# A change to a kernel

A Trainium2 kernel in Tile. Each change is traced through the code before it is run; then its result is given, and at the end why.

## The reference

~~~python
import numpy as np
import jax
import jax.numpy as jnp
def _softmax(x, axis=-1):
    return jax.nn.softmax(x, axis=axis)
def _gelu(x):
    return jax.nn.gelu(x, approximate=True)
def _silu(x):
    return jax.nn.silu(x)
def _sigmoid(x):
    return jax.nn.sigmoid(x)
def _layernorm(x, axis=-1, eps=1e-5):
    m = jnp.mean(x, axis=axis, keepdims=True)
    v = jnp.var(x, axis=axis, keepdims=True)
    return (x - m) / jnp.sqrt(v + eps)
def _scatter_add(tgt, idx, src, axis=0):
    return tgt.at[idx].add(src)
def _segment_sum(src, seg, n):
    return jax.ops.segment_sum(src, seg, n)
kernel_name = 'mk_adj_preln_d2_adj_512_aa432c'
def setup_inputs(seed: int = 0):
    np.random.seed(seed)
    _w = jnp.asarray
    def _rec_inputs():
        import jax
        import jax.numpy as jnp
        _gk = jax.random.key(seed)
        x = -0.0003929 + 0.9999 * jax.random.normal(jax.random.fold_in(_gk, 1), (32, 512, 512), jnp.float32)
        _w = (1.0 + jnp.arange(512, dtype=jnp.float32)) ** -0.5
        _w = _w / _w.mean()
        _pij = jnp.clip(0.03125 * _w[:, None] * _w[None, :], 0.0, 1.0)
        _a = jax.random.uniform(jax.random.fold_in(_gk, 2), (32, 512, 512)) < _pij
        _a = jnp.logical_or(_a, jnp.eye(512, dtype=bool))
        _af = _a.astype(jnp.float32)
        _af = _af * jax.random.uniform(jax.random.fold_in(_gk, 3), (32, 512, 512), jnp.float32, 0.05, 1)
        adj = _af
        _nm = jnp.ones((32, 512), dtype=bool)
        nodemask = jnp.where(_nm, 1.0, 0.0).astype(jnp.float32)
        return x, adj, nodemask
    x, adj, nodemask = _rec_inputs()
    def _L0_gnn_setup():
        import jax, jax.numpy as jnp
        import numpy as np
        EPS = 1e-06
        key = jax.random.key(seed)
        k1, k2, k3 = jax.random.split(key, 3)
        B, N, F, O = (8, 4096, 512, 512)
        x = jax.random.normal(k1, (B, N, F), dtype=jnp.float32)
        adj = jax.random.uniform(k2, (B, N, N), dtype=jnp.float32)
        W = jax.random.normal(k3, (O, 2 * F), dtype=jnp.float32) * (1.0 / np.sqrt(2 * F))
        return {'x': x, 'adj': adj, 'W': W}
    _L0_gnn_all = _L0_gnn_setup()
    _L0_gnn_in = {k: v for k, v in _L0_gnn_all.items() if k in ('W', )}
    del _L0_gnn_all
    def _L1_gnn_setup():
        import jax, jax.numpy as jnp
        import numpy as np
        B, N, IN_DIM, ATT_DIM = (2, 8192, 512, 512)
        key = jax.random.key(seed)
        k1, k2, k3, k4 = jax.random.split(key, 4)
        X = jax.random.normal(k1, (B, N, IN_DIM), dtype=jnp.float32)
        adj = jax.random.uniform(k2, (B, N, N), dtype=jnp.float32)
        mask = jnp.ones((B, N), dtype=jnp.float32)
        Wqk = jax.random.normal(k3, (IN_DIM, 2 * ATT_DIM), dtype=jnp.float32) / np.sqrt(IN_DIM)
        Wv = jax.random.normal(k4, (IN_DIM, IN_DIM), dtype=jnp.float32) / np.sqrt(IN_DIM)
        return {'X': X, 'adj': adj, 'mask': mask, 'Wqk': Wqk, 'Wv': Wv}
    _L1_gnn_all = _L1_gnn_setup()
    _L1_gnn_in = {k: v for k, v in _L1_gnn_all.items() if k in ('Wqk', 'Wv', )}
    del _L1_gnn_all
    return {
        "x": x,
        "adj": adj,
        "nodemask": nodemask,
        "L0_gnn_W": _L0_gnn_in["W"],
        "L1_gnn_Wqk": _L1_gnn_in["Wqk"],
        "L1_gnn_Wv": _L1_gnn_in["Wv"],
    }
def reference(x, adj, nodemask, L0_gnn_W, L1_gnn_Wqk, L1_gnn_Wv):
    import jax
    import jax.numpy as jnp
    def _L0_gnn_ref(x, adj, W):
        import jax, jax.numpy as jnp
        import numpy as np
        EPS = 1e-06
        deg = jnp.sum(adj, axis=-1, keepdims=True)
        agg = jnp.einsum('bij,bjf->bif', adj, x) / jnp.maximum(deg, EPS)
        cat = jnp.concatenate([x, agg], axis=2)
        out = jnp.einsum('bnf,of->bno', cat, W)
        return jax.nn.relu(out)
    def _L1_gnn_ref(X, adj, mask, Wqk, Wv):
        import jax, jax.numpy as jnp
        import numpy as np
        B, N, IN_DIM, ATT_DIM = (2, 8192, 512, 512)
        qk = X @ Wqk
        q, k = jnp.split(qk, 2, axis=-1)
        v = X @ Wv
        att_dim = q.shape[-1]
        inv_scale = 1.0 / jnp.sqrt(jnp.float32(att_dim))
        k_m = k * mask[:, :, None]
        agg = jnp.einsum('bij,bjd->bid', adj, k_m)
        w = inv_scale * mask * jnp.einsum('bid,bid->bi', q, agg)
        L = jax.nn.softmax(w, axis=1)[:, :, None] * v
        return L
    h = jnp.maximum(_layernorm(x, axis=-1), 0.0)
    x = x + _L0_gnn_ref(h, adj, L0_gnn_W)
    h = jnp.maximum(_layernorm(x, axis=-1), 0.0)
    x = x + _L1_gnn_ref(h, adj, nodemask, L1_gnn_Wqk, L1_gnn_Wv)
    return x
~~~

## The kernel

This version passes the check below. Parts that the changes do not touch are left out, as marked.

~~~python
import math
from contextlib import ExitStack
import concourse.bass as bass
import concourse.tile as tile
from concourse import mybir
from concourse.bass import ts
from concourse.masks import make_identity
from concourse._compat import with_exitstack
from concourse.bass_isa import ReduceOp
F32 = mybir.dt.float32
AF = mybir.ActivationFunctionType
ALU = mybir.AluOpType
AX = mybir.AxisListType
P = 128
DEG_EPS = 1e-6
LN_EPS = 1e-5
@with_exitstack
def kernel_body(
    ctx: ExitStack,
    tc: tile.TileContext,
    x: bass.AP,
    adj: bass.AP,
    nodemask: bass.AP,
    w0: bass.AP,
    wqk: bass.AP,
    wv: bass.AP,
    out: bass.AP,
):
    nc = tc.nc
    B, N, F = x.shape
    C = N // P
    H = F // 2
    Q = 4
    R = 32
    assert N == F == 512 and w0.shape[0] == F and wv.shape[1] == F and B > 3
    scale = 1.0 / math.sqrt(wqk.shape[1] // 2)
    const = ctx.enter_context(tc.tile_pool(name="const", bufs=1))
    big = ctx.enter_context(tc.tile_pool(name="big", bufs=1))
    small = ctx.enter_context(tc.tile_pool(name="small", bufs=2))
    dram = ctx.enter_context(tc.tile_pool(name="dram", bufs=2, space=bass.MemoryType.DRAM))
    ps_m = ctx.enter_context(tc.tile_pool(name="ps_m", bufs=8, space=bass.MemoryType.PSUM))
    LEFT = {1: 0, 2: 1, 3: 2, 4: 3, 5: 4, 6: 5, 7: 6}
    RIGHT = {1: 0, 2: 2, 3: 3, 4: 1, 5: 4, 6: 5, 7: 6}
    LEFT_IN = {1: 0, 2: 2, 3: 1, 4: 3, 5: 4, 6: 5, 7: 6}
    PLACE = {2: 0, 3: 1, 4: 2, 7: 3, 1: 4, 6: 5, 5: 6}
    AT = {p: j for j, p in PLACE.items()}
    ORDER = [1, 2, 6, 5, 7, 3, 4]
    def slots(tag, bufs, name, pool=None):
        return (pool or big).tile([P, 7, 2, H], F32, tag=tag, bufs=bufs, name=name)
    def block(name):
        return big.tile([P, 2, H], F32, tag="tmp", bufs=4, name=name)
    def mm_tile(name):
        return ps_m.tile([P, 2, H], F32, tag="m", name=name)
    def add(o, a, b, on=None):
        (on or nc.vector).tensor_tensor(o, a, b, op=ALU.add)
    def sub(o, a, b, on=None):
        (on or nc.vector).tensor_tensor(o, a, b, op=ALU.subtract)
    def copy(o, i):
        nc.scalar.activation(o, i, AF.Copy)
    def left_sums(s, on=None):
        return [
            lambda: add(s(4), s(2), s(3), on), lambda: sub(s(6), s(0), s(2), on),
            lambda: sub(s(5), s(4), s(0), on), lambda: sub(s(2), s(1), s(5), on),
        ]
    def right_sums(s, on=None):
        return [
            lambda: sub(s(4), s(1), s(0), on), lambda: sub(s(6), s(3), s(1), on),
            lambda: sub(s(5), s(3), s(4), on), lambda: sub(s(1), s(2), s(5), on),
        ]
    def of(t):
        return lambda i: t[:, i]
    def product(name, terms, place, finish):
        def m(k, p, first):
            n = 0
            for lt, rt in terms:
                right = rt(k)
                for rc in range(2):
                    for dk in range(2):
                        nc.tensor.matmul(
                            p[:, rc, :],
                            lt[:, LEFT[k], dk, ts(rc, P)],
                            right[:, dk, :],
                            start=first and n == 0,
                            stop=True,
                            skip_group_check=True,
                        )
                        n += 1
                yield
        pp = mm_tile(f"pp_{name}")
        yield from m(1, pp, True)
        c11 = place(0, 0)
        copy(c11, pp)
        pr = mm_tile(f"pr_{name}")
        yield from m(2, pr, True)
        finish(0, 0, c11, pr, c11)
        yield from m(6, pp, False)
        c12 = place(0, 1)
        copy(c12, pp)
        pq = mm_tile(f"pq_{name}")
        yield from m(5, pq, True)
        m5 = block(f"m5_{name}")
        copy(m5, pq)
        yield from m(7, pp, False)
        c22 = place(1, 1)
        copy(c22, pp)
        finish(1, 1, c22, m5, c22)
        yield from m(3, pq, False)
        finish(0, 1, c12, pq, c12)
        yield from m(4, pp, False)
        finish(1, 0, None, pp, None)
    def right(t):
        return lambda k: t[:, RIGHT[k]]
    def run(phase, n, plan):
        for i in range(n):
            if phase is not None:
                next(phase)
            for f in plan.get(i, []):
                f()
        if phase is not None:
            assert next(phase, "end") == "end"
    class Later:
        def __init__(self, tiles, c):
            self.tiles, self.c = tiles, c
        def __getitem__(self, k):
            return self.tiles[self.c][k]
    class Plan(dict):
        def at(self, n, f, *args):
            self.setdefault(n, []).append(lambda: f(*args))
    def by_rows(src):
        t = src.rearrange("(q c r) f -> q r c f", q=Q, c=C)
        return [t[q] for q in range(Q)]
    def load_rows(t, src):
        for q, rows in enumerate(by_rows(src)):
            nc.sync.dma_start(out=t[q * R:(q + 1) * R, :, :], in_=rows)
    def half_tile(name):
        return big.tile([P, 2, 512], F32, tag="n", bufs=2, name=name)
    def half_rows(t, src, h):
        for q, rows in enumerate(by_rows(src)):
            nc.sync.dma_start(out=t[q * R:(q + 1) * R, :, :], in_=rows[:, 2 * h:2 * h + 2, :])
    def exchange(src, name, t=None):
        if t is None:
            t = big.tile([P, 8, P], F32, tag="s", bufs=2, name=name)
        for q in range(Q):
            nc.sync.dma_start(out=t[q * R:(q + 1) * R, :, :], in_=src[:, :, ts(q, P)].rearrange("k r j -> r k j"))
        return t
    mhalf = const.tile([P, C], F32, name="mhalf")
    nc.vector.memset(mhalf, -0.5)
    X, AT_, DEG, W, Y, H1M, H1T, U, TV = ({} for _ in range(9))
    def xu_tile(name):
        return big.tile([P, C * 512], F32, tag="xu", bufs=2, name=name)
    def room_x(b):
        t = xu_tile(f"xu_{b}")
        X[b] = t.rearrange("p (c f) -> p c f", c=C)
        U[b] = t.rearrange("p (k i f) -> p k i f", k=4, i=2)
    def load_x(b):
        room_x(b)
        load_rows(X[b], x[b])
    def norm_tiles(name):
        k = name[0]
        mv = small.tile([P, C, 2], F32, tag=f"mv{k}", name=f"mv{name}")
        rstd = small.tile([P, C], F32, tag=f"rstd{k}", name=f"rstd{name}")
        nmr = small.tile([P, C], F32, tag=f"nmr{k}", name=f"nmr{name}")
        return mv, rstd, nmr
    def statistics(src, t, c, name):
        st = small.tile([P, 6], F32, tag="st", bufs=4, name=f"st{name}_{c}")
        nc.vector.bn_stats(st, src)
        nc.vector.bn_aggr(t[0][:, c, :], st)
    def variance(t, a=0, b=C):
        mv, rstd, nmr = t
        nc.vector.tensor_scalar(rstd[:, a:b], mv[:, a:b, 1], LN_EPS, None, op0=ALU.add)
        nc.gpsimd.tensor_tensor(rstd[:, a:b], rstd[:, a:b], mhalf[:, a:b], op=ALU.pow)
    def shift(t, a=0, b=C):
        mv, rstd, nmr = t
        nc.vector.scalar_tensor_tensor(
            nmr[:, a:b], mv[:, a:b, 0], -1.0, rstd[:, a:b], op0=ALU.mult, op1=ALU.mult
        )
    def normalize(o, i, t, c):
        nc.scalar.activation(o, i, AF.Relu, scale=t[1][:, c:c + 1], bias=t[2][:, c:c + 1])
    def scratch(tag, name):
        return dram.tile([C, P, 512], F32, tag=tag, name=name)
    def halves(d):
        return d.rearrange("(h c) (q r) j -> h (c q) r j", h=2, q=Q)
    class Turned:
        def __init__(self, tag, b):
            self.d = scratch(f"d{tag}", f"d{tag}_{b}")
            self.tag, self.b = tag, b
            self.s = {}
        def read(self, h):
            self.s[h] = exchange(halves(self.d)[h], f"s{self.tag}_{self.b}_{h}")
        def turn(self, h, dst):
            o = dst[:, 2 * h:2 * h + 2, :, :].rearrange("p a b (k r) -> p k (a b) r", r=R)
            nc.vector.transpose(o, self.s.pop(h).rearrange("p k (c r) -> p k c r", r=R))
        def turn_slot(self, h, a, slot):
            o = slot.rearrange("p (b k r) -> p k b r", b=2, r=R)
            nc.vector.transpose(o, self.s[h][:, :, ts(a, 2 * R)].rearrange("p k (c r) -> p k c r", r=R))
    class FrontH:
        def __init__(self, b):
            self.b = b
            self.to = Turned("hT", b)
            self.t = norm_tiles(f"0_{b}")
            self.n = {}
        def load(self, h, t=None):
            self.n[h] = half_tile(f"n_{self.b}_{h}") if t is None else t
            half_rows(self.n[h], x[self.b], h)
        def stats(self, c):
            statistics(self.n[c // 2][:, c % 2, :], self.t, c, f"0_{self.b}")
        def write(self, c):
            v = self.n[c // 2][:, c % 2, :]
            normalize(v, v, self.t, c)
            nc.sync.dma_start(out=self.to.d[c], in_=v)
        def turn(self, h):
            self.to.turn(h, hT)
        def sums(self, i):
            left_sums(of(hT))[i]()
    class FrontA:
        def __init__(self, b):
            self.b = b
            self.to = Turned("aT", b)
            DEG[b] = small.tile([P, C], F32, tag="deg", bufs=4, name=f"deg_{b}")
            self.rdeg = small.tile([P, C], F32, tag="rdeg", name=f"rdeg_{b}")
            self.n = {}
        def load(self, h):
            self.n[h] = half_tile(f"a_{self.b}_{h}")
            half_rows(self.n[h], adj[self.b], h)
        def sum(self, c):
            v = self.n[c // 2][:, c % 2, :]
            nc.scalar.activation(v, v, AF.Copy, accum_out=DEG[self.b][:, c:c + 1])
        def degrees(self, h):
            v = DEG[self.b][:, 2 * h:2 * h + 2]
            nc.vector.tensor_scalar(v, v, DEG_EPS, None, op0=ALU.max)
            nc.vector.reciprocal(self.rdeg[:, 2 * h:2 * h + 2], v)
        def factor(self):
            W[self.b] = small.tile([P, C], F32, tag="wd", bufs=3, name=f"wd_{self.b}")
            nc.gpsimd.tensor_tensor(W[self.b], DEG[self.b], mraw[:, :, self.b], op=ALU.mult)
        def write(self, c):
            v = self.n[c // 2][:, c % 2, :]
            nc.scalar.activation(v, v, AF.Copy, scale=self.rdeg[:, c:c + 1])
            nc.sync.dma_start(out=self.to.d[c], in_=v)
        def turn(self, h):
            if h == 0:
                AT_[self.b] = slots("aT", 1, f"aT_{self.b}")
            self.to.turn(h, AT_[self.b])
        def sums(self, i):
            left_sums(of(AT_[self.b]))[i]()
    class FrontH1:
        def __init__(self, b):
            self.b = b
            self.to = Turned("h1T", b)
            self.t = norm_tiles(f"1_{b}")
            self.x1 = dram.tile([P, 2048], F32, tag="dx1", name=f"dx1_{b}")
        def stats(self, c):
            statistics(X[self.b][:, c, :], self.t, c, f"1_{self.b}")
        def keep(self):
            nc.sync.dma_start(out=self.x1, in_=X[self.b].rearrange("p c f -> p (c f)"))
        def rows(self, c):
            return H1M[self.b][:, 2 * (c // 2):2 * (c // 2) + 2, c % 2, :]
        def write(self, c):
            if c == 0:
                H1M[self.b] = slots("yh", 1, f"h1m_{self.b}")
            normalize(self.rows(c), X[self.b][:, c, :].rearrange("p (a f) -> p a f", a=2), self.t, c)
            nc.sync.dma_start(out=self.to.d[c].rearrange("p (a f) -> p a f", a=2), in_=self.rows(c))
        def mask(self, c):
            nc.scalar.activation(self.rows(c), self.rows(c), AF.Copy, scale=mraw[:, c, self.b:self.b + 1])
        def masked_sums(self, i):
            right_sums(of(H1M[self.b]))[i]()
        def turn(self, h):
            if h == 0:
                H1T[self.b] = big.tile([P, 7, 7, P], F32, tag="h1T", bufs=1, name=f"h1T_{self.b}")
            for a in range(2):
                self.to.turn_slot(h, a, H1T[self.b][:, 2 * h + a, 0:4, :].rearrange("p i f -> p (i f)"))
        def sums(self, i):
            left_sums(lambda s: H1T[self.b][:, s, 0:4, :])[i]()
        def inner_sums(self, i, a, b, s4=None):
            swap = {0: 0, 1: 2, 2: 1, 3: 3, 4: 4, 5: 5, 6: 6}
            s = lambda n: H1T[self.b][:, a:b, swap[n], :]
            if i == 3 and s4 is not None:
                sub(s4[:, a:b, :], s(1), s(5))
            else:
                left_sums(s)[i]()
    class Stream:
        def __init__(self):
            self.d = dram.tile([7, P, 2, H], F32, tag="dw1", bufs=1, name="dw1")
            self.tiles = []
            self.n = 0
        def load(self):
            k = ORDER[self.n % 7]
            t = big.tile([P, 2, H], F32, tag="w1", bufs=4, name=f"w1_{self.n}")
            nc.sync.dma_start(out=t, in_=self.d[RIGHT[k]])
            self.tiles.append((k, t))
            self.n += 1
        def take(self, k):
            want, t = self.tiles.pop(0)
            assert want == k
            return t
    def into(t):
        def finish(r, c, o, p, s):
            if s is None:
                copy(t[:, 2 * r + c, :, :], p)
            else:
                add(o, p, s)
        return (lambda r, c: t[:, 2 * r + c, :, :]), finish
    def layer0_y(b):
        y = Y[b] = slots("yh", 1, f"y_{b}")
        return product(f"y_{b}", [(hT, right(w2R))], *into(y))
    def layer0_out(b, w1):
        def place(r, c):
            return block(f"o_{b}_{r}{c}")
        def finish(r, c, o, p, s):
            dst = X[b][:, 2 * r:2 * r + 2, ts(c, H)]
            if s is not None:
                add(o, p, s)
                p = o
            nc.vector.scalar_tensor_tensor(dst, p, 0.0, dst, op0=ALU.max, op1=ALU.add)
        return product(f"o_{b}", [(hT, w1), (AT_[b], right(Y[b]))], place, finish)
    def layer1_u(b):
        return product(f"u_{b}", [(AT_[b], right(H1M[b]))], *into(U[b]))
    def layer1_tv(b):
        t = TV[b] = tv
        left = H1T[b]
        def m(k, banks, first):
            for half in ((2, 1), (3, 0)):
                for n in half:
                    if first:
                        banks[n] = mm_tile(f"ptv_{b}_{k}_{n}")
                    for i, p in enumerate(range(2 * n, min(2 * n + 2, 7))):
                        j = AT[p]
                        nc.tensor.matmul(
                            banks[n][:, :, ts(i, P)],
                            left[:, LEFT[k], LEFT_IN[j], :],
                            mvR[:, RIGHT[k], RIGHT[j], :, :],
                            start=first and i == 0,
                            stop=True,
                            skip_group_check=True,
                        )
                yield half
        def part(o, n):
            first = [0, 4, 8, 10][n] + (2 if n < 2 else 3) * (o % 2)
            return t[:, o // 2, :, first:first + min(2, 7 - 2 * n), :].rearrange("p w b f -> p w (b f)")
        def parts(k, banks, first, use):
            for half in m(k, banks, first):
                yield
                for n in half:
                    use(n, banks[n][:, :, 0:P * min(2, 7 - 2 * n)])
        def keep(o):
            return lambda n, p: copy(part(o, n), p)
        def plus(o):
            return lambda n, p: add(part(o, n), p, part(o, n))
        pp, pr, pq, m5 = {}, {}, {}, {}
        def keep5(n, p):
            m5[n] = block(f"m5_tv_{b}_{n}")[:, :, 0:P * min(2, 7 - 2 * n)]
            copy(m5[n], p)
        yield from parts(1, pp, True, keep(0))
        yield from parts(2, pr, True, plus(0))
        yield from parts(6, pp, False, keep(1))
        yield from parts(5, pq, True, keep5)
        yield from parts(7, pp, False, lambda n, p: add(part(3, n), p, m5[n]))
        yield from parts(3, pq, False, plus(1))
        yield from parts(4, pp, False, keep(2))
    def layer1_one(b, which, held=None):
        t = TV[b] = tv
        left = H1T[b]
        def m(k, banks, first):
            for n in range(2):
                if first:
                    banks[n] = mm_tile(f"pw_{which}_{b}_{k}_{n}").rearrange("p a f -> p (a f)")
                for i, p in enumerate(range(4 * n, min(4 * n + 4, 7))):
                    j = AT[p]
                    s = LEFT[k]
                    nc.tensor.matmul(
                        banks[n][:, ts(i, P)],
                        held[:, s, :] if held is not None and j == 3 else left[:, s, LEFT_IN[j], :],
                        mvR[:, RIGHT[k], RIGHT[j], which, :],
                        start=first and i == 0,
                        stop=True,
                        skip_group_check=True,
                    )
                yield n
        def part(o, n):
            rows = t[:, o // 2, which]
            if n == 0:
                return rows[:, 0:8, :].rearrange("p (n c i) f -> p n c i f", n=2, c=2)[:, :, o % 2]
            return rows[:, 8 + 3 * (o % 2):11 + 3 * (o % 2), :]
        def like(n, p):
            if n == 0:
                return p.rearrange("p (n i f) -> p n i f", n=2, i=2)
            return p[:, 0:3 * P].rearrange("p (i f) -> p i f", f=P)
        def parts(k, banks, first, use):
            for n in m(k, banks, first):
                yield
                use(n, like(n, banks[n]))
        def keep(o):
            return lambda n, p: copy(part(o, n), p)
        def plus(o):
            return lambda n, p: add(part(o, n), p, part(o, n))
        pp, pr, pq, m5 = {}, {}, {}, {}
        def keep5(n, p):
            m5[n] = like(n, block(f"m5_w_{which}_{b}_{n}").rearrange("p a f -> p (a f)"))
            copy(m5[n], p)
        yield from parts(1, pp, True, keep(0))
        yield from parts(2, pr, True, plus(0))
        yield from parts(6, pp, False, keep(1))
        yield from parts(5, pq, True, keep5)
        yield from parts(7, pp, False, lambda n, p: add(part(3, n), p, m5[n]))
        yield from parts(3, pq, False, plus(1))
        yield from parts(4, pp, False, keep(2))
    def layer1_v(b, blocks):
        def finish(r, c, o, p, s):
            if s is not None:
                add(o, p, s)
                p = o
            blocks[r, c] = p
        lt = H1T[b][:, :, 0:4, :].rearrange("p s (d r) f -> p s d (r f)", d=2)
        def rt(k):
            return mvR[:, RIGHT[k], 0:4, 1, :].rearrange("p (d e) f -> p d e f", d=2)
        return product(f"v_{b}", [(lt, rt)], lambda r, c: block(f"v_{b}_{r}{c}"), finish)
    class Post:
        def __init__(self, b, f1):
            self.b, self.f1 = b, f1
            self.acc = small.tile([P, C], F32, tag="acc", name=f"acc_{b}")
            self.w = small.tile([P, C], F32, tag="w", name=f"w_{b}")
            self.e = small.tile([P, C], F32, tag="e", name=f"e_{b}")
            self.sm = small.tile([P, C], F32, tag="sm", name=f"sm_{b}")
            for n in ("top", "gtop", "ntop", "es", "gs", "rs"):
                setattr(self, n, small.tile([P, 1], F32, tag=n, name=f"{n}_{b}"))
            self.n = {}
        def recombine(self, i, rows, which, on=None):
            def s(j):
                p = PLACE[j]
                first, step = (4 + p, 3) if p >= 4 else (4 * (p // 2) + p % 2, 2)
                t = TV[self.b][:, :, which, first:first + step + 1:step, :]
                return t if rows is None else t[:, rows]
            o, x1, x2 = [(2, 1, 2), (1, 1, 6), (5, 1, 5), (3, 5, 3), (6, 1, 7), (7, 5, 7), (4, 6, 4)][i]
            add(s(o), s(x1), s(x2), on)
        def row(self, c, which):
            return TV[self.b][:, c // 2, which, 4 * (c % 2):4 * (c % 2) + 4, :].rearrange("p i f -> p (i f)")
        def dot(self, c):
            v = self.row(c, 0).rearrange("p (a f) -> p a f", a=2)
            u = U[self.b][:, 2 * (c // 2):2 * (c // 2) + 2, c % 2, :]
            nc.vector.scalar_tensor_tensor(
                v, v, 1.0, u, op0=ALU.mult, op1=ALU.mult, accum_out=self.acc[:, c:c + 1]
            )
        def scores(self):
            nc.vector.tensor_tensor(self.w, self.acc, W[self.b], op=ALU.mult)
            nc.vector.tensor_reduce(self.top, self.w, AX.X, ALU.max)
        def maximum(self):
            nc.gpsimd.partition_all_reduce(self.gtop, self.top, channels=P, reduce_op=ReduceOp.max)
        def shift(self):
            nc.vector.tensor_scalar(self.ntop, self.gtop, -1.0, None, op0=ALU.mult)
        def exponents(self):
            nc.scalar.activation(self.e, self.w, AF.Exp, bias=self.ntop)
        def row_sum(self):
            nc.vector.tensor_reduce(self.es, self.e, AX.X, ALU.add)
            nc.gpsimd.partition_all_reduce(self.gs, self.es, channels=P, reduce_op=ReduceOp.add)
        def weights(self):
            nc.vector.reciprocal(self.rs, self.gs)
            nc.vector.tensor_scalar(self.sm, self.e, self.rs, None, op0=ALU.mult)
        def apply(self, c):
            v = self.row(c, 1)
            nc.scalar.activation(v, v, AF.Copy, scale=self.sm[:, c:c + 1])
        def half(self, h):
            return TV[self.b][:, h, 1, 0:8, :].rearrange("p i f -> p (i f)")
        def add_x1(self, h):
            nc.gpsimd.dma_start(out=self.half(h), in_=self.f1.x1[:, ts(h, 1024)], accum_op=ALU.add)
        def load_x1(self):
            self.o = xu_tile(f"out_{self.b}").rearrange("p (c f) -> p c f", c=C)
            nc.sync.dma_start(out=self.o.rearrange("p c f -> p (c f)"), in_=self.f1.x1)
        def finish(self, r, c):
            v = self.blocks[r, c]
            for a in range(2):
                o = self.o[:, 2 * r + a, ts(c, H)]
                nc.vector.scalar_tensor_tensor(
                    o, v[:, a, :], self.sm[:, 2 * r + a:2 * r + a + 1], o, op0=ALU.mult, op1=ALU.add
                )
        def store_block(self, r, c):
            for q, dst in enumerate(by_rows(out[self.b])):
                (nc.scalar if q % 2 else nc.sync).dma_start(
                    out=dst[:, 2 * r:2 * r + 2, ts(c, H)], in_=self.o[q * R:(q + 1) * R, 2 * r:2 * r + 2, ts(c, H)]
                )
        def store(self, h):
            v = self.half(h).rearrange("p (c f) -> p c f", c=2)
            for q, dst in enumerate(by_rows(out[self.b])):
                nc.sync.dma_start(out=dst[:, 2 * h:2 * h + 2, :], in_=v[q * R:(q + 1) * R])
    wide = const.tile([P, 14, 2, H], F32, name="wide")
    w2R, hT = wide[:, 0:7], wide[:, 7:14]
    tv = const.tile([P, 2, 2, 14, P], F32, name="tv")
    def weight_source(src):
        return src.rearrange("(k r) j -> k r j", r=R)
    def turn_right(t, h, k, dst):
        nc.vector.transpose(
            dst[:, 2 * k + h, :, :].rearrange("p b (k r) -> p k b r", r=R),
            t[:, :, ts(k, 2 * R)].rearrange("p k (c r) -> p k c r", r=R),
        )
    def turn_rows(t, h, dst, ordered):
        t = t.rearrange("p k (a r) -> p k a r", r=R)
        if ordered:
            for q in range(2):
                o = dst.rearrange("p a (c q r) -> p q c a r", c=C, q=Q)[:, 2 * h + q]
                nc.vector.transpose(o, t[:, q * 4:(q + 1) * 4, :, :])
        else:
            nc.vector.transpose(dst[:, :, ts(h, H)].rearrange("p a (k r) -> p k a r", r=R), t)
    mraw = const.tile([P, C, B], F32, name="mraw")
    def in_order(t):
        return t.rearrange("p (c q r) -> p q c r", c=C, q=Q)
    def natural(t):
        return t.rearrange("p (q c r) -> p q c r", c=C, q=Q)
    held = {}
    def turn_chunk(src, c, name):
        p = held[name, c] = mm_tile(f"{name}_{c}").rearrange("p a f -> p (a f)")
        for k in range(C):
            nc.tensor.transpose(p[:, ts(k, P)], src[:, ts(k, P)], held["identity"])
    def keep_chunk(dst, c, name, by=copy):
        by(
            dst[:, 2 * (c // 2):2 * (c // 2) + 2, :, ts(c % 2, P)],
            held.pop((name, c)).rearrange("p (a b i) -> p a b i", a=2, b=2),
        )
    FH, FA, F1 = {}, {}, {}
    stream = Stream()
    mv_shape = [P, 7, 7, 2, P]
    def mv_tile(name):
        return big.tile(mv_shape, F32, tag="mv", bufs=1, name=name)
    def chain(p, f, n):
        p.at(n(2), f.keep)
        p.at(n(0), f.stats, 2)
        p.at(n(0), shift, f.t, 0, 2)
        p.at(n(0), f.write, 0)
        p.at(n(1), f.stats, 3)
        p.at(n(1), variance, f.t, 2, 4)
        p.at(n(1), f.write, 1)
        p.at(n(2), shift, f.t, 2, 4)
        p.at(n(3), f.write, 2)
        p.at(n(3), f.mask, 0)
        p.at(n(4), f.write, 3)
        p.at(n(4), f.mask, 1)
        p.at(n(5), f.masked_sums, 0)
        p.at(n(5), f.mask, 2)
        p.at(n(6), f.mask, 3)
    def start():
        late = big.tile([P, 7, 7, P], F32, tag="h1T", bufs=1, name="late").rearrange("p s i f -> p (s i f)")
# ... lines 539 to 544 left out
        for h in range(2):
            half_rows(X[0][:, 2 * h:2 * h + 2, :], x[0], h)
            s2.append(exchange(weight_source(w0[:, F:2 * F])[8 * h:8 * h + 8], f"sw2_{h}"))
        fa = FA[0] = FrontA(0)
        fa.load(0)
        fa.load(1)
        room = mv_tile("room").rearrange("p s i a f -> p (s i a f)")
        def rows16(n):
            return room[:, n:n + 2048].rearrange("p (k f) -> p k f", f=P)
        w1R = room[:, 0:3584].rearrange("p (s b f) -> p s b f", s=7, b=2)
        s1 = exchange(weight_source(w0[:, 0:F]), "sw1", rows16(3584))
        fh = FH[1] = FrontH(1)
        for h in range(2):
            fh.load(h, room[:, 9728 + 1024 * h:9728 + 1024 * (h + 1)].rearrange("p (c f) -> p c f", c=2))
        sq = exchange(weight_source(wqk[:, 0:F]), "swq", rows16(5632))
        sk = exchange(weight_source(wqk[:, F:2 * F]), "swk", rows16(7680))
# ... lines 561 to 565 left out
        load_rows(wvN, wv)
        spare = mm_tile("spare").rearrange("p a f -> p (a f)")
        for n in range(9):
            nc.tensor.matmul(spare, still[:, 0:P], still, start=True, stop=True)
        t = norm_tiles("0_0")
        h0 = hT
        def chunk(c):
            return block(f"h_{c}").rearrange("p a f -> p (a f)")
        v = {}
        def normal(c):
            v[c] = chunk(c)
            nc.scalar.activation(
                in_order(v[c]), natural(X[0][:, c, :]), AF.Relu, scale=t[1][:, c:c + 1], bias=t[2][:, c:c + 1]
            )
# ... lines 580 to 596 left out
        r2, l0 = right_sums(of(w2R)), left_sums(of(h0))
        a0 = AT_[0] = slots("aT", 1, "aT_0")
        rows = {}
        def scale_a(c):
            rows[c] = block(f"a_{c}").rearrange("p a f -> p (a f)")
            nc.scalar.activation(
                in_order(rows[c]), natural(fa.n[c // 2][:, c % 2, :]), AF.Copy, scale=fa.rdeg[:, c:c + 1]
            )
# ... lines 605 to 609 left out
        for c in range(2, 4):
            p.at(0, turn_chunk, Later(v, c), c, "h")
            p.at(0, keep_chunk, h0, c, "h", copy if c == 2 else nc.vector.tensor_copy)
        p.at(0, l0[0])
        p.at(0, l0[2])
# ... lines 615 to 637 left out
        for f in right_sums(of(Y[0])):
            f()
        fb = FA[1] = FrontA(1)
        p = Plan()
        p.at(0, keep_chunk, a0, 2, "a")
# ... lines 643 to 666 left out
        def mask_order():
            nc.vector.tensor_copy(in_order(mask_by), natural(mask_sb))
        def mask_turn():
            m = held["pmk"] = mm_tile("pmk").rearrange("p a f -> p (a f)")[:, 0:C * B].rearrange("p (c b) -> p c b", c=C)
            for c in range(C):
                nc.tensor.transpose(m[:, c, :], mask_by[:, ts(c, P)], identity[:B, :B])
        def mask_keep():
            copy(mraw, held["pmk"])
# ... lines 675 to 682 left out
        def multiply(d):
            m = held["m", d] = mm_tile(f"pm_{d}")
            for a in range(C):
                nc.tensor.matmul(
                    m.rearrange("p a f -> p (a f)"), wqT[:, a, ts(d, P)], wkT[:, a, :],
                    start=(a == 0), stop=(a == C - 1),
                )
        def place(d, which, src):
            nc.scalar.activation(
                mv[:, 2 * (d // 2):2 * (d // 2) + 2, 2 * (d % 2):2 * (d % 2) + 2, which, :],
                src.rearrange("p (a b f) -> p a b f", a=2, b=2), AF.Copy, scale=1.0 if which else scale,
            )
        def outer(s):
            return mv[:, s, 0:4, :, :].rearrange("p i a f -> p (i a f)")
        def inner(s):
            return mv[:, :, s, :, :].rearrange("p s a f -> p s (a f)")
# ... lines 699 to 722 left out
    with tc.manual_schedule(engines=engines):
        weights, mvR, values = start()
        post = None
        for i in range(B):
# ... lines 727 to 730 left out
            if i > 0:
# ... lines 732 to 740 left out
                if i == 1:
# ... lines 742 to 749 left out
                    FH[3] = FrontH(3)
                    p.at(12, FH[3].load, 0)
                    p.at(13, FH[3].load, 1)
                f1 = F1[i - 1]
                for k in range(4):
# ... lines 755 to 762 left out
                for k in range(4):
                    p.at(2 + k, f1.inner_sums, k, 0, 7)
                if 1 < i and i + 2 < B:
                    fh = FH[i + 2]
                    late = i == 2
                    if late:
                        p.at(3, fh.load, 0)
                        p.at(5, fh.load, 1)
                    for c in range(C):
                        p.at((6 if late else 3) + c, fh.stats, c)
                        p.at([11, 12, 13, 13][c] if late else 10 + c, fh.write, c)
                    p.at(9 if late else 7, variance, fh.t)
                    p.at(10 if late else 9, shift, fh.t)
                if more:
                    th = FH[i + 1]
                    p.at(6 if i == 2 else 4, th.to.read, 1)
                    p.at(11, th.turn, 0)
                if 1 < i and i + 2 < B:
                    fa = FA[i + 2] = FrontA(i + 2)
                    p.at(12, fa.load, 0)
                p.at(12, f.stats, 0)
                p.at(12, f.stats, 1)
# ... lines 785 to 792 left out
                if last:
                    p.at(1, FA[i].factor)
                p.at(3, shift, f.t, 2, 4)
                for c in range(C):
                    p.at([2, 3, 5, 6][c], f.write, c)
                    p.at(8 + c, f.mask, c)
                p.at(1, f.keep)
                for k in range(4):
                    p.at([10, 12, 12, 12][k], f.masked_sums, k)
                if 1 < i and i + 2 < B:
                    p.at(1, fa.load, 1)
                    for h in range(2):
                        for c in range(2):
                            p.at(4 + 4 * h + 2 * c, fa.sum, 2 * h + c)
                        p.at(8 + 4 * h, fa.degrees, h)
                if i == 1:
                    fa = FA[3] = FrontA(3)
                    p.at(11, fa.load, 0)
                    p.at(13, fa.load, 1)
                    fh = FH[3]
                    for c in range(C):
                        p.at(4 + c, fh.stats, c)
                        p.at(9 + c, fh.write, c)
                    p.at(7, variance, fh.t)
                    p[9].insert(0, lambda t=fh.t: shift(t))
                if more:
                    p.at(3, th.turn, 1)
# ... lines 820 to 823 left out
                if not last:
                    for k in range(7):
                        p.at(12 + k // 4, post.recombine, k, 0, 0)
                    run(layer1_tv(i - 1), 14, p)
                else:
                    t_plan, v_plan = Plan(), Plan()
                    for n, fs in p.items():
                        (t_plan if n < 7 else v_plan)[2 * n % 14] = fs
                    for k in range(7):
                        v_plan.at(1 + 2 * (k // 4), post.recombine, k, None, 0)
# ... lines 834 to 840 left out
            if more:
                p.at(0, f.turn, 0)
                p.at(1, f.turn, 1)
                p.at(2, FA[i + 1].to.read, 0)
                p.at(3, FA[i + 1].to.read, 1)
                for n in range(4):
                    p.at(0, stream.load)
            if i == 0:
                fh = FH[2]
                p[0].insert(0, lambda: FA[1].write(2))
                p[0].insert(1, lambda: FA[1].write(3))
                p.at(1, fh.load, 1)
                for c in range(C):
                    p.at(3 + c, fh.stats, c)
                p.at(6, variance, fh.t)
                for d in range(C):
                    p.at(1 + d, values[d])
                p.at(6, weights[0])
            elif more:
# ... lines 860 to 869 left out
                elif i + 2 < B:
                    for c in range(C):
                        p.at(c, fa.write, c)
                if 1 < i and i + 3 < B:
                    FH[i + 3] = FrontH(i + 3)
                    p.at(6, FH[i + 3].load, 0)
            else:
                p.at(0, f.turn, 0)
# ... lines 878 to 882 left out
                s4 = big.tile([P, 8, P], F32, tag="s", bufs=2, name="s4")
# ... lines 884 to 890 left out
            if more:
                p = Plan()
                fb = FA[i + 1]
                p.at(2, fb.turn, 0)
                p.at(3, fb.turn, 1)
                p.at(4, fb.sums, 0)
                p.at(4, fb.sums, 2)
                p.at(1, load_x, i + 1)
                if i + 2 < B:
                    p.at(5, FH[i + 2].to.read, 0)
                if i > 0:
                    p.at(0, post.shift)
                    p.at(1, post.exponents)
                    p.at(2, post.row_sum)
                    p.at(4, post.weights)
                    for k in range(7):
                        p.at(3 + k // 2, post.recombine, k, None, 1)
                p.at(2, FA[i].factor)
                if i == 0:
                    p.at(0, shift, fh.t)
                    for c in range(C):
                        p.at([3, 4, 5, 5][c], fh.write, c)
                    for k in range(1, 4):
                        p.at(3 + k, weights[k])
                    FA[2] = FrontA(2)
                    p.at(5, FA[2].load, 0)
                    p.at(6, FA[2].load, 1)
                elif i == 1:
                    p.at(0, fa.degrees, 1)
                    for c in range(C):
                        p.at(2 + c, fa.write, c)
                    FH[4] = FrontH(4)
                elif i + 3 < B:
                    p.at(0, FH[i + 3].load, 1)
                run(layer0_y(i + 1), 7, p)
        final = Post(B - 1, F1[B - 1])
        p = Plan()
        for k in range(7):
            p.at(3 + k, post.recombine, k, None, 1)
        final.load_x1()
        for c in range(C):
            p.at(10 + c, post.apply, c)
        p.at(11, post.add_x1, 0)
        p.at(13, post.add_x1, 1)
        p.at(2, lambda: add(mvR[:, :, 1, 1, :], mvR[:, :, 4, 1, :], mvR[:, :, 0, 1, :]))
        for k in range(7):
            p.at(12 + k // 4, final.recombine, k, 0, 0)
        p.at(13, final.dot, 0)
        p.at(13, final.dot, 1)
        run(layer1_one(B - 1, 0, s4), 14, p)
        final.blocks = {}
        p = Plan()
        for k in range(7):
            p.at(0, final.recombine, k, 1, 0)
        p.at(0, final.dot, 2)
        p.at(0, final.dot, 3)
        p.at(0, final.scores)
        p.at(0, final.maximum)
        p.at(3, post.store, 0)
        p.at(5, post.store, 1)
        p.at(3, final.shift)
        p.at(4, final.exponents)
        p.at(4, final.row_sum)
        p.at(4, final.weights)
        p.at(4, final.finish, 0, 0)
        p.at(5, final.store_block, 0, 0)
        p.at(5, final.finish, 1, 1)
        p.at(5, final.store_block, 1, 1)
        p.at(6, final.finish, 0, 1)
        run(layer1_v(B - 1, final.blocks), 7, p)
        final.store_block(0, 1)
        final.finish(1, 0)
        final.store_block(1, 0)
_INS = ['x', 'adj', 'nodemask', 'L0_gnn_W', 'L1_gnn_Wqk', 'L1_gnn_Wv']
_OUTS = [((32, 512, 512), 'float32')]
def kernel(**inputs):
    import numpy as _np
    import concourse.bacc as _bacc
    import concourse.tile as _tile
    from concourse import mybir as _mybir
    from concourse.bass_utils import run_bass_kernel_spmd as _run
    nc = _bacc.Bacc("TRN2", target_bir_lowering=False, num_devices=1)
    arrays, args = {}, []
    for name in _INS:
        a = _np.ascontiguousarray(inputs[name])
        arrays[f"in_{name}_dram"] = a
        args.append(nc.dram_tensor(f"in_{name}_dram", a.shape, _mybir.dt.from_np(a.dtype), kind="ExternalInput").ap())
    for i, (shape, dtype) in enumerate(_OUTS):
        dt = _mybir.dt.from_np(_np.dtype(dtype))
        args.append(nc.dram_tensor(f"out_{i}_dram", shape, dt, kind="ExternalOutput").ap())
    with _tile.TileContext(nc) as tc:
        kernel_body(tc, *args)
    r = _run(nc, [arrays], core_ids=[0])
    got = tuple(r.results[0][f"out_{i}_dram"] for i in range(len(_OUTS)))
    return got[0]
~~~

## The check

Each version is built for the chip and then run in the instruction-level simulator with its race detector on. The run must end, and the outputs must be finite and agree with the reference within bounds. A version can fail by a data race, a semaphore race, a deadlock, NaN or inf, wrong values, a read of memory that it has not written, or a refusal by the build. The simulator fills memory that was never written with NaN and refuses most reads of bytes that still belong to an earlier tile. Tile gives a tile its slot at its first write; tiles of one tag take their slots in the order in which the code first writes them, while other ready work may be reordered; a deadlock over slots is found when the kernel is built.

## Change 1, to the kernel above

~~~diff
--- before.py
+++ after.py
@@ -38,7 +38,8 @@
     big = ctx.enter_context(tc.tile_pool(name="big", bufs=1))
     small = ctx.enter_context(tc.tile_pool(name="small", bufs=2))
     dram = ctx.enter_context(tc.tile_pool(name="dram", bufs=2, space=bass.MemoryType.DRAM))
-    ps_m = ctx.enter_context(tc.tile_pool(name="ps_m", bufs=8, space=bass.MemoryType.PSUM))
+    ps_m = ctx.enter_context(tc.tile_pool(name="ps_m", bufs=6, space=bass.MemoryType.PSUM))
+    ps_r = ctx.enter_context(tc.tile_pool(name="ps_r", bufs=2, space=bass.MemoryType.PSUM))
     LEFT = {1: 0, 2: 1, 3: 2, 4: 3, 5: 4, 6: 5, 7: 6}
     RIGHT = {1: 0, 2: 2, 3: 3, 4: 1, 5: 4, 6: 5, 7: 6}
     LEFT_IN = {1: 0, 2: 2, 3: 1, 4: 3, 5: 4, 6: 5, 7: 6}
@@ -51,6 +52,8 @@
         return big.tile([P, 2, H], F32, tag="tmp", bufs=4, name=name)
     def mm_tile(name):
         return ps_m.tile([P, 2, H], F32, tag="m", name=name)
+    def seed_tile(name):
+        return ps_r.tile([P, 2, H], F32, tag="r", name=name)
     def add(o, a, b, on=None):
         (on or nc.vector).tensor_tensor(o, a, b, op=ALU.add)
     def sub(o, a, b, on=None):
@@ -69,7 +72,7 @@
         ]
     def of(t):
         return lambda i: t[:, i]
-    def product(name, terms, place, finish):
+    def product(name, terms, place, finish, seed=False):
         def m(k, p, first):
             n = 0
             for lt, rt in terms:
@@ -88,18 +91,31 @@
                 yield
         pp = mm_tile(f"pp_{name}")
         yield from m(1, pp, True)
-        c11 = place(0, 0)
-        copy(c11, pp)
-        pr = mm_tile(f"pr_{name}")
-        yield from m(2, pr, True)
-        finish(0, 0, c11, pr, c11)
-        yield from m(6, pp, False)
-        c12 = place(0, 1)
-        copy(c12, pp)
-        pq = mm_tile(f"pq_{name}")
-        yield from m(5, pq, True)
-        m5 = block(f"m5_{name}")
-        copy(m5, pq)
+        if seed:
+            pr = seed_tile(f"pr_{name}")
+            copy(pr, pp)
+            pq = mm_tile(f"pq_{name}")
+            yield from m(5, pq, True)
+            m5 = block(f"m5_{name}")
+            copy(m5, pq)
+            yield from m(6, pp, False)
+            c12 = place(0, 1)
+            copy(c12, pp)
+            yield from m(2, pr, False)
+            finish(0, 0, None, pr, None)
+        else:
+            c11 = place(0, 0)
+            copy(c11, pp)
+            pr = mm_tile(f"pr_{name}")
+            yield from m(2, pr, True)
+            finish(0, 0, c11, pr, c11)
+            yield from m(6, pp, False)
+            c12 = place(0, 1)
+            copy(c12, pp)
+            pq = mm_tile(f"pq_{name}")
+            yield from m(5, pq, True)
+            m5 = block(f"m5_{name}")
+            copy(m5, pq)
         yield from m(7, pp, False)
         c22 = place(1, 1)
         copy(c22, pp)
@@ -313,7 +329,7 @@
             nc.vector.scalar_tensor_tensor(dst, p, 0.0, dst, op0=ALU.max, op1=ALU.add)
         return product(f"o_{b}", [(hT, w1), (AT_[b], right(Y[b]))], place, finish)
     def layer1_u(b):
-        return product(f"u_{b}", [(AT_[b], right(H1M[b]))], *into(U[b]))
+        return product(f"u_{b}", [(AT_[b], right(H1M[b]))], *into(U[b]), seed=b + 1 == B)
     def layer1_tv(b):
         t = TV[b] = tv
         left = H1T[b]
@@ -321,7 +337,7 @@
             for half in ((2, 1), (3, 0)):
                 for n in half:
                     if first:
-                        banks[n] = mm_tile(f"ptv_{b}_{k}_{n}")
+                        banks[n] = (seed_tile if n < 2 and k != 1 else mm_tile)(f"ptv_{b}_{k}_{n}")
                     for i, p in enumerate(range(2 * n, min(2 * n + 2, 7))):
                         j = AT[p]
                         nc.tensor.matmul(
@@ -393,13 +409,22 @@
         def plus(o):
             return lambda n, p: add(part(o, n), p, part(o, n))
         pp, pr, pq, m5 = {}, {}, {}, {}
+        def seed(n, p):
+            pr[n] = seed_tile(f"pr_{which}_{b}_{n}").rearrange("p a f -> p (a f)")
+            copy(like(n, pr[n]), p)
         def keep5(n, p):
             m5[n] = like(n, block(f"m5_w_{which}_{b}_{n}").rearrange("p a f -> p (a f)"))
             copy(m5[n], p)
-        yield from parts(1, pp, True, keep(0))
-        yield from parts(2, pr, True, plus(0))
-        yield from parts(6, pp, False, keep(1))
-        yield from parts(5, pq, True, keep5)
+        if b + 1 == B:
+            yield from parts(1, pp, True, seed)
+            yield from parts(5, pq, True, keep5)
+            yield from parts(6, pp, False, keep(1))
+            yield from parts(2, pr, False, keep(0))
+        else:
+            yield from parts(1, pp, True, keep(0))
+            yield from parts(2, pr, True, plus(0))
+            yield from parts(6, pp, False, keep(1))
+            yield from parts(5, pq, True, keep5)
         yield from parts(7, pp, False, lambda n, p: add(part(3, n), p, m5[n]))
         yield from parts(3, pq, False, plus(1))
         yield from parts(4, pp, False, keep(2))
@@ -412,7 +437,7 @@
         lt = H1T[b][:, :, 0:4, :].rearrange("p s (d r) f -> p s d (r f)", d=2)
         def rt(k):
             return mvR[:, RIGHT[k], 0:4, 1, :].rearrange("p (d e) f -> p d e f", d=2)
-        return product(f"v_{b}", [(lt, rt)], lambda r, c: block(f"v_{b}_{r}{c}"), finish)
+        return product(f"v_{b}", [(lt, rt)], lambda r, c: block(f"v_{b}_{r}{c}"), finish, seed=True)
     class Post:
         def __init__(self, b, f1):
             self.b, self.f1 = b, f1
@@ -471,10 +496,10 @@
                 nc.vector.scalar_tensor_tensor(
                     o, v[:, a, :], self.sm[:, 2 * r + a:2 * r + a + 1], o, op0=ALU.mult, op1=ALU.add
                 )
-        def store_block(self, r, c):
+        def store_block(self, r, a, b):
             for q, dst in enumerate(by_rows(out[self.b])):
                 (nc.scalar if q % 2 else nc.sync).dma_start(
-                    out=dst[:, 2 * r:2 * r + 2, ts(c, H)], in_=self.o[q * R:(q + 1) * R, 2 * r:2 * r + 2, ts(c, H)]
+                    out=dst[:, 2 * r:2 * r + 2, a:b], in_=self.o[q * R:(q + 1) * R, 2 * r:2 * r + 2, a:b]
                 )
         def store(self, h):
             v = self.half(h).rearrange("p (c f) -> p c f", c=2)
@@ -909,11 +934,11 @@
                 if i == 0:
                     p.at(0, shift, fh.t)
                     for c in range(C):
-                        p.at([3, 4, 5, 5][c], fh.write, c)
+                        p.at([4, 5, 6, 6][c], fh.write, c)
                     for k in range(1, 4):
                         p.at(3 + k, weights[k])
                     FA[2] = FrontA(2)
-                    p.at(5, FA[2].load, 0)
+                    p.at(6, FA[2].load, 0)
                     p.at(6, FA[2].load, 1)
                 elif i == 1:
                     p.at(0, fa.degrees, 1)
@@ -953,14 +978,13 @@
         p.at(4, final.row_sum)
         p.at(4, final.weights)
         p.at(4, final.finish, 0, 0)
-        p.at(5, final.store_block, 0, 0)
+        p.at(5, final.store_block, 0, 0, H)
         p.at(5, final.finish, 1, 1)
-        p.at(5, final.store_block, 1, 1)
         p.at(6, final.finish, 0, 1)
         run(layer1_v(B - 1, final.blocks), 7, p)
-        final.store_block(0, 1)
+        final.store_block(0, H, 2 * H)
         final.finish(1, 0)
-        final.store_block(1, 0)
+        final.store_block(1, 0, 2 * H)
 _INS = ['x', 'adj', 'nodemask', 'L0_gnn_W', 'L1_gnn_Wqk', 'L1_gnn_Wv']
 _OUTS = [((32, 512, 512), 'float32')]
 def kernel(**inputs):
~~~

### Trace

1. The diff, in order.
   - Pools: `ps_m` goes from 8 to 6 bufs, and `ps_r` with 2 bufs is new, along with `seed_tile`.
   - `product`: gains `seed`. That branch copies M1 into a `ps_r` bank and runs products 5, 6, 2 instead of 2, 6, 5.
   - `layer1_u`: seeded for b = B-1 only.
   - `layer1_tv`: banks n = 0, 1 for k = 2 and 5 come from `ps_r`.
   - `layer1_one`: for b = B-1, a seeded `pr` and the same new order.
   - `layer1_v`: seeded.
   - `store_block`: takes columns a:b.
   - i == 0 plan of `layer0_y(1)`: `fh.write` moves from slots 3,4,5,5 to 4,5,6,6, and `FA[2].load(0)` moves from 5 to 6.
   - Tail: three stores, two of them changed in width.

2. PSUM space. One tile is [P, 2, 256] fp32, which is 2048 B, one bank. 6 + 2 = 8 banks, exactly the PSUM. It fits.

3. Does the seeded bank have its written-bits set when `m(2, pr, False)` arrives? The PSUM page of the Trainium skill says ScalarE writes leave the bits alone, and that a matmul without the first flag adds only where a bit is set. The users of `ps_r` before `layer1_u(31)` are the `layer1_tv` tiles for b = 0..30. For n = 0, p is 0, 1; for n = 1, p is 2, 3. The matmul with i = 0 starts and writes columns 0-127 and 256-383. The one with i = 1 writes 128-255 and 384-511 without a start. All 512 columns over 128 partitions end with bits set, in both slots, since `pr[1]`, `pr[0]`, `pq[1]`, `pq[0]` alternate over two bufs. The bits stay set and the seed is added to.

4. The seeded algebra. `pr` = M1, then + M2, is C11, which `finish(0, 0, None, pr, None)` copies out through `into`. `pp` holds M1 when `copy(pr, pp)` reads it, and m(6) adds to it afterwards. Product 5 does not touch `pp`, so c12 is M1+M6 as before. m(7) follows m(6) on `pp`, so the sums match. In `layer1_v`, `finish(0, 0, None, pr, None)` stores `blocks[0,0] = pr`, a PSUM tile. `final.finish(0, 0)` uses `v[:, a, :]` as its one PSUM tensor on VectorE, with `self.sm` and `o` in SBUF. That is legal.

5. Does `final.finish(0, 0)` still follow its producer? `product` yields after each m. In `layer1_v` with one term, trips 0..6 yield after M1, M5, M6, M2, M7, M3, M4. The finish for (0,0) runs on resuming for trip 4, before that trip's plan. `final.finish(0, 0)` is in plan 4, so the block exists. `(1,1)` is placed on resuming for trip 5 and used in plan 5; `(0,1)` on trip 6 and used in plan 6. These hold.

6. The weights order in `layer1_one`. `seed(n, p)` copies `like(n, ...)` shapes: [P,2,2,128] for n = 0 and [P,3,128] for n = 1, on both sides. `m(2, pr, False)` finds `banks[n]` filled for both n. `keep(0)` writes part 0 from M1+M2. `plus(1)` after it needs part 1 = M1+M6, written by `keep(1)`. `tv` part 0 is now written later, at k = 2 (trips 6 and 7, used up to trip 8), while `final.recombine` with `which` 0 is at 12. Does the plan read part 0 earlier? `post.recombine(k, None, 1)` at 3.. uses plane 1, so no.

7. Slots in `ps_m` at 6. In `layer1_tv`, `pp` holds 4 and `pr` 2. `pq` for n = 2, 3 takes the `pr` slots after `plus(0)`, which comes earlier in code. In `layer1_one`, `pp` 2 and `pq` 2 fit. In start-up, `turn_chunk` and `multiply` hold tiles as well, and the plans that would show how many are live at once (lines 580-722) are left out. Nothing printed exceeds six.

8. The stores. `store_block(0, 0, H)`, then `(0, H, 2H)`, then `(1, 0, 2H)` cover rows 0-1 columns 0-511 and rows 2-3 columns 0-511. `finish(1, 1)` and `finish(1, 0)` both precede the last store. Coverage is complete.

9. Now the moved writes of i == 0. The plan for `layer0_y(1)` is built in this order. First comes `if i + 2 < B: p.at(5, FH[i + 2].to.read, 0)`, so list 5 begins with `FH[2].to.read(0)`. Later, `p.at([4, 5, 6, 6][c], fh.write, c)` appends with `fh = FH[2]`: write 0 to list 4, write 1 to list 5, writes 2 and 3 to list 6. `Plan.at` appends, and `run` calls the list in order. So trip 5 issues `to.read(0)` and only then `fh.write(1)`.

10. What does that read cover? `scratch` is `[C, P, 512]`, and `halves` splits it with h = 2, c = 2, so `halves(self.d)[0]` is chunks 0 and 1. `exchange` reads `src[:, :, ts(q, P)]` for all k = (c q) = 8, hence all 128 rows of both chunks. Chunk 0 was written in trip 4. Chunk 1 is written by `dma_start(out=self.to.d[c], in_=v)` with c = 1, which comes after the read in code. Before the change, writes 0 and 1 were at 3 and 4, ahead of the read at 5.

11. Could something else supply chunk 1? Tag `dhT` has 2 DRAM bufs. Batch 0 goes through `turn_chunk` in the printed start-up, `FH[1]` writes its own `dhT` tile, and `FH[2]` takes a fresh one. Its chunk 1 has never been written. Tile follows traced order, so it holds the write behind the read, not the reverse. Nothing repairs the order, and the case is certain rather than schedule-dependent. The bytes go to `s`, then through `th.turn(0)` into `hT` for batch 2, and its outputs would be ruined too.

12. `FA[2].load` against the `n` slots: both loads at 6 come after `fh.write` 2 and 3 in that list, and both old halves are finished by then. No slot cycle appears.

13. Weighing. The seeding, banks, stores and slots hold as far as printed. The certain fault is `FH[2].to.read(0)` ahead of `fh.write(1)` in trip 5 of `layer0_y(1)`: a read of DRAM scratch never written. The NaN fill could make the same fault appear as NaN, but the unwritten read is met first. An unseen slot deadlock in start-up ranks far below. The forecast is a failure by a read of unwritten memory.

Verdict before the run: it reads memory that it has not written, or goes out of bounds (chance of passing: 4 in 100).

### Result

The version produced NaN or inf.

~~~text
NonfiniteError: dhT_2_474 has 16384 nan elements, 50%
~~~

## Trying a fix

Step 10 found this: `dhT_2` is the scratch of `FH[2]`. One DMA of `exchange` reads 8 x 32 x 128 = 32768 elements; chunk 1 supplies 16384, the message's 50%. For `i == 0`, the read must follow `fh.write(1)`, so it moves to slot 6, keeping the delayed writes.

~~~diff
--- before.py
+++ after.py
@@ -923,5 +923,5 @@
                 p.at(1, load_x, i + 1)
                 if i + 2 < B:
-                    p.at(5, FH[i + 2].to.read, 0)
+                    p.at(6 if i == 0 else 5, FH[i + 2].to.read, 0)
                 if i > 0:
                     p.at(0, post.shift)
~~~

Chunks 0 and 1 are now written in slots 4 and 5, before `to.read(0)` opens list 6; `to.read(1)` follows in the next iteration, after all four writes. The `s` tile is first written slightly later, still before its turn, and other batches keep slot 5. The build evidently completed, so no slot deadlock was met there. The remaining risk is a hidden fault in the seeded products of the last batch, whose written-bits appear sound. Chance of passing: 91 in 100.

The patched version passed the check.

The run confirms that reading after write 1 cures the fault in the simulator; the patched version was not run on a chip. The delayed writes all stay. The patch gives up one slot of lead for `FH[2].to.read(0)` and also puts it behind `weights[2]` in code. Adding the read to slot 5 after the `fh.write` loop would be another place to mend.

## Why change 1 failed

A read takes only what was written before it in traced order, and, as the check states, memory never written holds NaN in the simulator. Before the change, the slots 3 and 4 of writes 0 and 1 put both chunks ahead of the read at 5.

Tile would hold the later write behind this read. A chip would turn whatever bytes the scratch held into `hT` and give wrong results for batch 2 (not run).

The trace in hindsight. Steps 9 to 11 decided it and reached the real cause. The forecast outcome missed in form: step 13's "the unwritten read is met first" is false, since the message is a `NonfiniteError` on the NaN fill.

Step 1's "two of them changed in width" is false: only `store_block(1, 0, 2 * H)` changes, from H to 2H; `(0, 0, H)` and `(0, H, 2 * H)` cover the old columns.

Step 3's range "b = 0..30" for the `layer1_tv` tiles is one too long. `run(layer1_tv(i - 1), 14, p)` stands under `if not last`, and the last pass takes the `else` branch with `t_plan` and `v_plan`, so the range ends at b = 29. The finding on the written-bits stands, since the earlier batches already set them in both slots.

Step 7 rested partly on left-out start-up lines. The result shows that the build found no slot deadlock. The patched version has the same seeding, banks and stores, so its pass settles those doubts for the simulator only.

To carry over. When writes to a scratch tile move to later slots of an issue plan, list the calls of each slot in append order and check that every chunk a read covers is written before it, including a read that shares a slot with a write.
